# GRU gate biases moved into the PSUM accumulators, with ScalarE reading the gates from PSUM and the scratch tiles and semaphores rearranged to match

A Trainium2 kernel in raw Bass, reviewed for correctness before it was run.

## The reference

~~~python
import numpy as np
import jax
import jax.numpy as jnp
def _softmax(x, axis=-1):
    return jax.nn.softmax(x, axis=axis)
def _gelu(x):
    return jax.nn.gelu(x, approximate=True)
def _silu(x):
    return jax.nn.silu(x)
def _sigmoid(x):
    return jax.nn.sigmoid(x)
def _layernorm(x, axis=-1, eps=1e-05):
    m = jnp.mean(x, axis=axis, keepdims=True)
    v = jnp.var(x, axis=axis, keepdims=True)
    return (x - m) / jnp.sqrt(v + eps)
def _scatter_add(tgt, idx, src, axis=0):
    return tgt.at[idx].add(src)
def _segment_sum(src, seg, n):
    return jax.ops.segment_sum(src, seg, n)
kernel_name = 'mk_cond_resid_d2_seqx_r4_56b5e0'
def setup_inputs(seed: int=0):
    np.random.seed(seed)
    _w = jnp.asarray
    def _rec_inputs():
        import jax
        import jax.numpy as jnp
        _rk = jax.random.key(seed)
        x = -0.000125 + 0.9999 * jax.random.normal(jax.random.fold_in(_rk, 1), (128, 64, 512), jnp.float32)
        _lenS = 64 - jax.random.randint(jax.random.fold_in(_rk, 7), (128,), 0, max(1, 64 // 4) + 1, jnp.int32)
        _lenS2 = 64 - jax.random.randint(jax.random.fold_in(_rk, 8), (128,), 0, max(1, 64 // 4) + 1, jnp.int32)
        cond_2048 = 0.000782532 + 0.100527 * jax.random.normal(jax.random.fold_in(_rk, 11), (128, 512), jnp.float32)
        return (x, cond_2048)
    x, cond_2048 = _rec_inputs()
    def _L0_cond_setup():
        import jax, jax.numpy as jnp
        import numpy as np
        key = jax.random.key(seed)
        k1, k2, k3 = jax.random.split(key, 3)
        B, L, D, K = (4, 1024, 512, 4)
        x = jax.random.normal(k1, (B, L, D), dtype=jnp.float32)
        w = jax.random.normal(k2, (K, 1, D), dtype=jnp.float32) * 0.1
        b = jax.random.normal(k3, (D,), dtype=jnp.float32) * 0.1
        return {'x': x, 'w': w, 'b': b}
    _L0_cond_all = _L0_cond_setup()
    _L0_cond_in = {k: v for k, v in _L0_cond_all.items() if k in ('b',)}
    del _L0_cond_all
    def _L1_cond_setup():
        import jax, jax.numpy as jnp
        import numpy as np
        B, T, D = (16, 128, 512)
        key = jax.random.key(seed)
        k0, k1, k2, k3 = jax.random.split(key, 4)
        scale = 1.0 / np.sqrt(D)
        return {'initial_state': jax.random.normal(k0, (B, D), jnp.float32), 'inputs': jax.random.normal(k1, (B, T, D), jnp.float32), 'W_ih': jax.random.normal(k2, (D, 3 * D), jnp.float32) * scale, 'W_hh': jax.random.normal(k3, (D, 3 * D), jnp.float32) * scale, 'b_ih': jnp.zeros((3 * D,), jnp.float32), 'b_hh': jnp.zeros((3 * D,), jnp.float32)}
    _L1_cond_all = _L1_cond_setup()
    _L1_cond_in = {k: v for k, v in _L1_cond_all.items() if k in ('W_ih', 'W_hh', 'b_ih', 'b_hh')}
    del _L1_cond_all
    return {'x': x, 'cond_2048': cond_2048, 'L0_cond_b': _L0_cond_in['b'], 'L1_cond_W_ih': _L1_cond_in['W_ih'], 'L1_cond_W_hh': _L1_cond_in['W_hh'], 'L1_cond_b_ih': _L1_cond_in['b_ih'], 'L1_cond_b_hh': _L1_cond_in['b_hh']}
def reference(x, cond_2048, L0_cond_b, L1_cond_W_ih, L1_cond_W_hh, L1_cond_b_ih, L1_cond_b_hh):
    import jax
    import jax.numpy as jnp
    def _L0_cond_ref(x, w, b):
        import jax, jax.numpy as jnp
        import numpy as np
        K = w.shape[0]
        D = x.shape[-1]
        y = jax.lax.conv_general_dilated(x, w, window_strides=(1,), padding=[(K - 1, 0)], feature_group_count=D, dimension_numbers=('NWC', 'WIO', 'NWC'))
        return y + b
    def _L1_cond_ref(initial_state, inputs, W_ih, W_hh, b_ih, b_hh):
        import jax, jax.numpy as jnp
        import numpy as np
        B, T, D = (16, 128, 512)
        def cell(h, x):
            gi = x @ W_ih + b_ih
            gh = h @ W_hh + b_hh
            i_r, i_z, i_n = jnp.split(gi, 3, axis=-1)
            h_r, h_z, h_n = jnp.split(gh, 3, axis=-1)
            r = jax.nn.sigmoid(i_r + h_r)
            z = jax.nn.sigmoid(i_z + h_z)
            n = jnp.tanh(i_n + r * h_n)
            h_new = (1.0 - z) * n + z * h
            return (h_new, h_new)
        xs = jnp.swapaxes(inputs, 0, 1)
        _, hs = jax.lax.scan(cell, initial_state, xs)
        return jnp.swapaxes(hs, 0, 1)
    x = x + _L0_cond_ref(x, cond_2048[:, None, :], L0_cond_b)
    x = x + _L1_cond_ref(cond_2048, x, L1_cond_W_ih, L1_cond_W_hh, L1_cond_b_ih, L1_cond_b_hh)
    return x
_drawn_inputs = setup_inputs
def setup_inputs(seed=0):
    import zlib
    import numpy as np
    out = dict(_drawn_inputs(seed))
    spreads = {'L1_cond_b_ih': (0.0, 0.1), 'L1_cond_b_hh': (0.0, 0.272)}
    factors = {}
    for name, (base, spread) in spreads.items():
        noise = np.random.default_rng([zlib.crc32(name.encode()), seed]).standard_normal(out[name].shape)
        drawn = base * np.exp(spread * noise) if base else spread * noise
        out[name] = jnp.asarray(drawn.astype(out[name].dtype))
    for name, factor in factors.items():
        out[name] = (out[name] * factor).astype(out[name].dtype)
    return out
~~~

## The kernel before

This version passed the check below.

~~~python
from contextlib import ExitStack
import concourse.bass as bass
from concourse import mybir
P = 128
F32 = mybir.dt.float32
F32R = mybir.dt.float32r
ALU = mybir.AluOpType
ACT = mybir.ActivationFunctionType
KW = 4
RING = 4
SLICE = 32
PIECE = 8
BANK = 512
def conv_residual_gru(
    nc: bass.Bass,
    x: bass.AP,
    taps: bass.AP,
    conv_b: bass.AP,
    w_ih: bass.AP,
    w_hh: bass.AP,
    b_ih: bass.AP,
    b_hh: bass.AP,
    out: bass.AP,
):
    B, T, D = x.shape
    K = taps.shape[0]
    NG = w_ih.shape[1]
    assert B == P and 2 * T == P and NG == 3 * D and D == 4 * P == BANK and K >= T and taps.shape[1] == D
    KB = D // P
    CH = D // (2 * P)
    GROUPS = P // SLICE
    PIECES = SLICE // PIECE
    NPIECE = CH * GROUPS * PIECES
    QUAD = 32
    QUADS = P // QUAD
    BPAIRS = BANK // P
    NBANK = CH * P // BPAIRS
    PBANKS = PIECE // BPAIRS
    STRIPS = P // SLICE
    def x_strip(k, q):
        c, g = k // 2, k % 2 * 2 + q // 2
        return c * 2 * P + q % 2 * P + g * SLICE
    R, Z, N = 0, D, 2 * D
    GROUP_BANKS = NBANK // (CH * GROUPS)
    GCOLS = T * 2 * SLICE
    xres = nc.dram_tensor("xres", [2, KB, B, T, 2 * SLICE], F32, kind="Internal").ap()
    top = [2048]
    def place(name, cols, dtype=F32, parts=P):
        t = nc.alloc_sbuf_tensor_at(name, [parts, cols], dtype, offset=top[0])
        top[0] += cols * KW
        return t
    x0_at = top[0]
    x_sb = [place(f"x_sb{c}", B * P) for c in range(CH)]
    x1_at = x0_at + B * P * KW
    toep1_at = top[0]
    top[0] += T * P * KW
    diag_at = top[0]
    diag = [place(f"diag{n}", PIECE * P) for n in range(2)]
    conv_bias = place("conv_bias", D)
    ident = place("ident", P + T)
    window_at = top[0]
    window = place("window", P + T, F32R)
    in_matrix = place("in_matrix", T)
    taps_at = top[0]
    taps_hi, taps_lo = (place(n, CH * P, F32R) for n in ("taps_hi", "taps_lo"))
    toep0_at = top[0]
    top[0] = toep1_at
    toep_span = place("toep_span", (toep0_at - toep1_at) // KW + T * P)
    to_toep0 = (toep0_at - toep1_at) // KW
    toep = [toep_span[:, to_toep0:to_toep0 + T * P], toep_span[:, 0:T * P]]
    stage_at = top[0]
    stages = [place("stage0", GCOLS)]
    assert top[0] <= nc.SBUF_PARTITION_SIZE_BYTES - 64
    QUARTER = B // 4
    assert QUARTER * P == GCOLS
    top[0] = x1_at + 3 * GCOLS * KW
    stages.append(place("stage1", GCOLS))
    assert top[0] == toep1_at
    top[0] = toep0_at
    stages.append(place("stage2", GCOLS))
    assert T * P // 2 == GCOLS and GROUPS == 4
    top[0] = x0_at
    kept = place("kept", GROUPS * GCOLS)
    top[0] = x0_at + (GROUPS - 1) * GCOLS * KW
    stages.append(place("stage3", GCOLS))
    assert top[0] <= x1_at
    top[0] = stage_at
    taps_sb = place("taps_sb", CH * P)
    taps_plus = place("taps_plus", CH * P)
    lag0_row = place("lag0_row", 1)
    top[0] = taps_at
    h = place("h", D)
    assert top[0] <= toep0_at
    top[0] = window_at
    x0_stored = place("x0_stored", D // 2)
    assert top[0] <= taps_at
    top[0] = toep0_at
    raw = [place(f"w_{name}_raw", KB * NG) for name in ("ih", "hh")]
    assert top[0] <= stage_at + GCOLS * KW
    top[0] = x1_at
    hi, lo = [], []
    for name in ("ih", "hh"):
        hi.append(place(f"w_{name}_hi", KB * NG, F32R))
        lo.append(place(f"w_{name}_lo", KB * NG, F32R))
    assert top[0] <= diag_at
    top[0] = diag_at
    hT_hi, hT_lo, xT_hi, xT_lo = (place(n, D, F32R) for n in ("hT_hi", "hT_lo", "xT_hi", "xT_lo"))
    x0_kept = place("x0_kept", D // 2)
    assert top[0] <= diag_at + (2 * PIECE * P + D) * KW
    top[0] = toep0_at
    bias_ih, bias_hh, bias_rz = place("bias_ih", NG), place("bias_hh", NG), place("bias_rz", N)
    xT = place("xT", D)
    x_quads1, x_quads2, xt0 = place("x_quads1", D), place("x_quads2", D), place("xt0", D)
    assert top[0] <= toep0_at + KB * NG * KW
    out_t0, out_t1 = place("out_t0", D), place("out_t1", D)
    pre_r, pre_z, r, z, n_gate = (place(n, D) for n in ("pre_r", "pre_z", "r", "z", "n_gate"))
    new_h, new_x, reset_h, pre_n = (place(n, D) for n in ("new_h", "new_x", "reset_h", "pre_n"))
    h_less_n = place("h_less_n", D)
    assert top[0] <= stage_at + GCOLS * KW
    top[0] = x0_at
    xt1, xt2, xt3 = (place(f"xt{n}", D) for n in (1, 2, 3))
    x_quads0, x_quads3 = place("x_quads0", D), place("x_quads3", D)
    out_t2, out_t3 = place("out_t2", D), place("out_t3", D)
    assert top[0] <= x0_at + GCOLS * KW
    xt = [xt0, xt1, xt2, xt3]
    x_quads = [x_quads0, x_quads1, x_quads2, x_quads3]
    out_t = [out_t0, out_t1, out_t2, out_t3]
    def stage(g):
        if g >= GROUPS:
            return kept[:, (g - GROUPS) * GCOLS:(g - GROUPS + 1) * GCOLS]
        return stages[g][:, :]
    ctx = ExitStack()
    with ctx:
        bank = [ctx.enter_context(nc.psum_tensor(f"bank{n}", [P, BANK], F32)) for n in range(8)]
        ps_r, ps_z, ps_in, ps_hn, _, ps_hT = bank[:6]
        ps_x0 = (bank[4], ps_hn)
        def sem(name):
            return ctx.enter_context(nc.semaphore(name))
        taps_loaded = sem("taps_loaded")
        lag0_row_set = sem("lag0_row_set")
        taps_plus_ready = sem("taps_plus_ready")
        taps_hi_ready = sem("taps_hi_ready")
        taps_lo_ready = sem("taps_lo_ready")
        window_ready = sem("window_ready")
        in_matrix_set = sem("in_matrix_set")
        x_loaded = [sem(f"x_loaded{c}") for c in range(CH)]
        shift_done = sem("shift_done")
        toep_even_ready = sem("toep_even_ready")
        toep_odd_ready = sem("toep_odd_ready")
        bias_loaded = sem("bias_loaded")
        diag_zeroed = sem("diag_zeroed")
        ident_set = sem("ident_set")
        diag_ready = sem("diag_ready")
        conv_done = sem("conv_done")
        stage_ready = sem("stage_ready")
        xres_stored = [sem(f"xres_stored{g}") for g in range(CH * GROUPS)]
        group0_stored = [sem(f"group0_stored{n}") for n in range(2)]
        group1_stored = [sem(f"group1_stored{n}") for n in range(2)]
        early_stored = sem("early_stored")
        raw_loaded = [sem(f"raw_loaded_{name}") for name in ("ih", "hh")]
        w_hi_ready = sem("w_hi_ready")
        w_lo_ready = sem("w_lo_ready")
        w_lo_pool_ready = sem("w_lo_pool_ready")
        h0_loaded = sem("h0_loaded")
        x0_stored_loaded = sem("x0_stored_loaded")
        x0_kept_ready = sem("x0_kept_ready")
        bias_ih_loaded = sem("bias_ih_loaded")
        bias_hh_loaded = sem("bias_hh_loaded")
        bias_rz_ready = sem("bias_rz_ready")
        xt_loaded = [sem(f"xt_loaded{n}") for n in range(RING)]
        x_quads_loaded = [sem(f"x_quads_loaded{n}") for n in range(RING)]
        xT0_done = sem("xT0_done")
        xT0_hi_ready = sem("xT0_hi_ready")
        xT0_lo_ready = sem("xT0_lo_ready")
        xT_ready = sem("xT_ready")
        xT_hi_ready = sem("xT_hi_ready")
        xT_lo_ready = sem("xT_lo_ready")
        hT_done = sem("hT_done")
        hT_hi_ready = sem("hT_hi_ready")
        hT_lo_ready = sem("hT_lo_ready")
        gi_done = sem("gi_done")
        gh_r_done = sem("gh_r_done")
        gh_n_done = sem("gh_n_done")
        gh_z_done = sem("gh_z_done")
        new_x_ready = sem("new_x_ready")
        pre_r_ready = sem("pre_r_ready")
        r_ready = sem("r_ready")
        new_h_ready = sem("new_h_ready")
        reset_h_ready = sem("reset_h_ready")
        pre_n_ready = sem("pre_n_ready")
        n_ready = sem("n_ready")
        h_less_n_ready = sem("h_less_n_ready")
        pre_z_ready = sem("pre_z_ready")
        z_ready = sem("z_ready")
        z_part_ready = sem("z_part_ready")
        h_ready = sem("h_ready")
        out_ready = sem("out_ready")
        out_stored = [sem(f"out_stored{n}") for n in range(RING)]
        ROUNDS = T // RING
        assert T % RING == 0 and ROUNDS >= 3
        def rounds(eng, peel_first, body):
            if peel_first:
                for u in range(RING):
                    body(0, u)
            with eng.Fori(1 if peel_first else 0, ROUNDS - 1) as i:
                for u in range(RING):
                    body(i, u)
            for u in range(RING):
                body(ROUNDS - 1, u)
        def first(i, u):
            return not isinstance(i, bass.RuntimeValue) and i == 0 and u == 0
        def last(i, u):
            return not isinstance(i, bass.RuntimeValue) and i == ROUNDS - 1 and u == RING - 1
        def split_order(which):
            parts = [(k, g) for k in range(KB) for g in (R, Z, N)] if which == 0 else \
                    [(k, g) for g in (R, N, Z) for k in range(KB)]
            return [(k, g, slice(k * NG + g, k * NG + g + D)) for k, g in parts]
        def on_pool(which, k, g):
            return (k > 0 and g == N) if which == 0 else (k >= 2 and g == Z)
        def number(which, k, g):
            parts = [(w, kk, gg) for w in range(which + 1) for kk, gg, _ in split_order(w)]
            parts = parts[:parts.index((which, k, g)) + 1]
            return sum(on_pool(*part) == on_pool(which, k, g) for part in parts)
        LOW_DVE, LOW_POOL = number(1, 1, Z), number(1, KB - 1, Z)
        def low_weights(eng, which, cols):
            return eng.tensor_tensor(lo[which][:, cols], raw[which][:, cols],
                                     hi[which][:, cols].bitcast(F32), ALU.subtract)
        block = ctx.enter_context(nc.Block())
        def to_toeplitz(copy, u):
            first = toep_span[:, u * PIECE:(u + 1) * PIECE]
            both = bass.AP(first.tensor, first.offset,
                           [first.ap[0], [to_toep0, CH], [T * PIECE, P // PIECE], [1, PIECE]])
            return copy(both, bank[u % 8][:, 0:CH * P].rearrange("p (c n i) -> p c n i", c=CH, i=PIECE),
                        in_matrix[:, u:u + 1])
        def load_taps(eng, half):
            for_both = taps[K - T:K, :].rearrange("s (c h i) -> s h c i", c=CH, h=2)[:, half]
            eng.dma_start(taps_sb[half * T:(half + 1) * T, :].rearrange("s (c i) -> s c i", c=CH),
                          for_both).then_inc(taps_loaded, 16)
        def store_times(eng, g, u0, u1, done):
            columns = slice(u0 * 2 * SLICE, u1 * 2 * SLICE)
            eng.dma_start(xres[g % 2, g // 2, :, u0:u1, :].rearrange("b u e -> b (u e)"),
                         stage(g)[:, columns]).then_inc(done, 16)
        late_groups = range(GROUPS, CH * GROUPS)
        @block.sync
        def _(sp):
            def load_x(c, b0, b1):
                for half in range(2):
                    ch = (2 * c + half) * P
                    sp.dma_start(
                        x_sb[c][half * T:(half + 1) * T, b0 * P:b1 * P].rearrange("s (b i) -> s b i", i=P),
                        x[b0:b1, :, ch:ch + P].rearrange("b s i -> s b i"),
                    ).then_inc(x_loaded[c], 16)
            def store_group(g):
                sp.wait_ge(stage_ready, (g + 1) * GROUP_BANKS)
                sp.dma_start(xres[g % 2, g // 2].rearrange("b u e -> b (u e)"), stage(g)).then_inc(xres_stored[g], 16)
            load_taps(sp, 0)
            load_x(0, 0, B)
            load_x(1, 0, 3 * QUARTER)
            sp.wait_ge(stage_ready, GROUP_BANKS)
            store_times(sp, 0, 0, T // 2, group0_stored[0])
            sp.wait_ge(stage_ready, 2 * GROUP_BANKS)
            for n in range(2):
                store_times(sp, 1, n * T // 2, (n + 1) * T // 2, group1_stored[n])
            for n in range(2):
                sp.wait_ge(group1_stored[n], 16)
                load_x(1, 3 * QUARTER + n * QUARTER // 2, 3 * QUARTER + (n + 1) * QUARTER // 2)
            store_group(2)
            store_times(sp, 0, T // 2, T, group0_stored[1])
            store_group(3)
            sp.wait_ge(diag_ready, NPIECE // CH)
            sp.wait_ge(xres_stored[2], 16)
            def load_weights(which, w):
                for k in range(KB):
                    for q in range(STRIPS):
                        row = k * P + q * SLICE if which else x_strip(k, q)
                        sp.dma_start(raw[which][q * SLICE:(q + 1) * SLICE, k * NG:(k + 1) * NG],
                                     w[row:row + SLICE, :]).then_inc(raw_loaded[which], 16)
            load_weights(0, w_ih)
            def load_xt(u, back):
                for g in range(2):
                    sp.dma_start(
                        xt[u][:, :].rearrange("b (k g e) -> b g k e", k=KB, g=2)[:, g],
                        xres[g, :, :, bass.ds(back, 1), :].rearrange("k b o e -> b k (o e)"),
                    ).then_inc(xt_loaded[u], 16)
            def load_x_quads(u, back):
                for q in range(QUADS):
                    g, e = q // 2, q % 2 * SLICE
                    sp.dma_start(
                        x_quads[u][q * QUAD:(q + 1) * QUAD, :].rearrange("p (w a) -> p w a", a=SLICE),
                        xres[g, :, :, bass.ds(back, 1), e:e + SLICE].rearrange("k (Q p) o a -> p (k Q) (o a)", Q=QUADS),
                    ).then_inc(x_quads_loaded[u], 16)
            sp.dma_start(h[:, :], taps).then_inc(h0_loaded, 16)
            sp.wait_ge(xres_stored[3], 16)
            for n in range(2):
                sp.wait_ge(group0_stored[n], 16)
            for g in range(2):
                sp.dma_start(x0_stored[:, :].rearrange("b (k g e) -> b g k e", g=2, e=2 * SLICE)[:, g],
                             xres[g, 0:KB // CH, :, T - 1, :].rearrange("k b e -> b k e")).then_inc(x0_stored_loaded, 16)
            load_weights(1, w_hh)
            sp.wait_ge(w_lo_ready, number(0, KB - 1, Z))
            sp.wait_ge(w_lo_pool_ready, number(0, KB - 1, N))
            sp.dma_start(bias_ih[:, :], b_ih.partition_broadcast(P)).then_inc(bias_ih_loaded, 16)
            sp.wait_ge(early_stored, 16 * len(late_groups))
            load_x_quads(1, T - 2)
            sp.dma_start(bias_hh[:, :], b_hh.partition_broadcast(P)).then_inc(bias_hh_loaded, 16)
            load_xt(0, T - 1)
            load_x_quads(2, T - 3)
            for g in late_groups[:2]:
                store_times(sp, g, 0, T - RING, xres_stored[g])
            sp.wait_ge(xres_stored[GROUPS], 16)
            sp.wait_ge(x0_kept_ready, 1)
            load_x_quads(3, T - 4)
            for t in (1, 2, 3):
                load_xt(t, T - 1 - t)
            for g in late_groups[2:]:
                store_times(sp, g, 0, T - RING, xres_stored[g])
            for g in late_groups[1:]:
                sp.wait_ge(xres_stored[g], 16)
            def step(i, u):
                sp.wait_ge(out_ready, i * RING + u + 1)
                t = i * RING + u
                sp.dma_start(out[:, bass.ds(t, 1), :].rearrange("b o d -> b (o d)"),
                             out_t[u][:, :]).then_inc(out_stored[u], 16)
                if isinstance(i, bass.RuntimeValue) or i < ROUNDS - 1:
                    load_xt(u, T - 1 - RING - u - i * RING)
                    load_x_quads(u, T - 1 - RING - u - i * RING)
            rounds(sp, False, step)
            for u in range(RING):
                sp.wait_ge(out_stored[u], 16 * ROUNDS)
        @block.gpsimd
        def _(pool):
            def ones_where(out, base, pattern):
                return nc.gpsimd.affine_select(out=out, in_=out, compare_op=ALU.not_equal, fill=1.0, base=base,
                                               pattern=pattern, channel_multiplier=1)
            nc.gpsimd.memset(lag0_row[:, :], 0.0).then_inc(lag0_row_set, 1)
            for n in range(2):
                pool.wait_ge(lag0_row_set, n + 1)
                ones_where(lag0_row[:, :], 1 - (n + 1) * T, [[0, 1]]).then_inc(lag0_row_set, 1)
            nc.gpsimd.memset(ident[:, :], 0.0).then_inc(ident_set, 1)
            pool.wait_ge(ident_set, 1)
            ones_where(ident[:, :], 0, [[-1, P + T]]).then_inc(ident_set, 1)
            nc.gpsimd.memset(in_matrix[:, :], 1.0).then_inc(in_matrix_set, 1)
            pool.wait_ge(in_matrix_set, 1)
            nc.gpsimd.affine_select(out=in_matrix[0:T, :], in_=in_matrix[0:T, :], compare_op=ALU.is_ge, fill=0.0,
                                    base=T - 1, pattern=[[-1, T]], channel_multiplier=-1).then_inc(in_matrix_set, 1)
            pool.wait_ge(in_matrix_set, 2)
            for n in range(2):
                nc.gpsimd.memset(diag[n][:, :], 0.0).then_inc(diag_zeroed, 1)
            for which in range(2):
                for n, (k, g, cols) in enumerate(split_order(which)):
                    if on_pool(which, k, g):
                        pool.wait_ge(w_hi_ready, which * KB * 3 + n + 1)
                        low_weights(nc.gpsimd, which, cols).then_inc(w_lo_pool_ready, 1)
            pool.wait_ge(bias_ih_loaded, 16)
            pool.wait_ge(bias_hh_loaded, 16)
            pool.wait_ge(w_lo_pool_ready, LOW_POOL)
            pool.wait_ge(w_lo_ready, number(0, KB - 1, Z))
            for g in (R, Z):
                nc.gpsimd.tensor_tensor(bias_rz[:, g:g + D], bias_ih[:, g:g + D], bias_hh[:, g:g + D],
                                        ALU.add).then_inc(bias_rz_ready, 1)
        @block.scalar
        def _(act):
            load_taps(act, 1)
            act.dma_start(conv_bias[:, :], conv_b.partition_broadcast(P)).then_inc(bias_loaded, 16)
            act.wait_ge(ident_set, 2)
            nc.scalar.activation(window[:, :], ident[:, :], ACT.Copy).then_inc(window_ready, 1)
            act.wait_ge(taps_plus_ready, CH)
            nc.scalar.activation(taps_hi[:, :], taps_plus[:, :], ACT.Copy).then_inc(taps_hi_ready, 1)
            act.wait_ge(in_matrix_set, 2)
            for u in range(0, T, 2):
                act.wait_ge(shift_done, u + 1)
                to_toeplitz(lambda o, i, m: nc.scalar.activation(o, i, ACT.Identity, scale=m),
                            u).then_inc(toep_even_ready, 1)
            act.wait_ge(diag_zeroed, 2)
            for p in range(NPIECE):
                c, i0 = p // (NPIECE // CH), p % (NPIECE // CH) * PIECE
                if p == 0:
                    act.wait_ge(toep_even_ready, T // 2)
                    act.wait_ge(toep_odd_ready, T // 2)
                if p >= 2:
                    act.wait_ge(conv_done, (p - 1) * PBANKS)
                for half in range(2):
                    rows = slice(half * T, (half + 1) * T)
                    m = nc.scalar.activation(
                        diag[p % 2][rows, :].rearrange("s (i h u) -> s i h u", i=PIECE, h=2)[:, :, half, :],
                        toep[c][rows, i0 * T:(i0 + PIECE) * T].rearrange("s (u i) -> s i u", u=T), ACT.Copy)
                m.then_inc(diag_ready, 1)
            def x0_hi(half):
                cols = slice(half * D // 2, (half + 1) * D // 2)
                act.wait_ge(xT0_done, half + 1)
                nc.scalar.activation(xT_hi[:, cols], ps_x0[half][:, 0:D // 2], ACT.Copy).then_inc(xT0_hi_ready, 1)
            act.wait_ge(conv_done, NBANK)
            x0_hi(0)
            for which in range(2):
                act.wait_ge(raw_loaded[which], 16 * KB * STRIPS)
                for n, (k, g, cols) in enumerate(split_order(which)):
                    nc.scalar.activation(hi[which][:, cols], raw[which][:, cols], ACT.Copy).then_inc(w_hi_ready, 1)
                    if which == 0 and n == 2:
                        act.wait_ge(stage_ready, NBANK)
                        for late in late_groups:
                            store_times(act, late, T - RING, T, early_stored)
                    if which == 0 and n == 4:
                        x0_hi(1)
                    if which == 0 and n == 6:
                        act.wait_ge(hT_done, 1)
                        nc.scalar.activation(hT_hi[:, :], ps_hT[:, :], ACT.Copy).then_inc(hT_hi_ready, 1)
            def step(i, u):
                t = i * RING + u
                if not last(i, u):
                    act.wait_ge(gi_done, t + 1)
                    act.wait_ge(xT_ready, t + 1)
                    nc.scalar.activation(xT_hi[:, :], xT[:, :], ACT.Copy).then_inc(xT_hi_ready, 1)
                act.wait_ge(pre_r_ready, t + 1)
                nc.scalar.activation(r[:, :], pre_r[:, :], ACT.Sigmoid).then_inc(r_ready, 1)
                act.wait_ge(pre_n_ready, t + 1)
                nc.scalar.activation(n_gate[:, :], pre_n[:, :], ACT.Tanh).then_inc(n_ready, 1)
                act.wait_ge(pre_z_ready, t + 1)
                nc.scalar.activation(z[:, :], pre_z[:, :], ACT.Sigmoid).then_inc(z_ready, 1)
                if not last(i, u):
                    act.wait_ge(hT_done, t + 2)
                    nc.scalar.activation(hT_hi[:, :], ps_hT[:, :], ACT.Copy).then_inc(hT_hi_ready, 1)
            rounds(act, False, step)
        @block.vector
        def _(dve):
            dve.wait_ge(taps_loaded, 16 * 2)
            dve.wait_ge(lag0_row_set, 3)
            for c in range(CH):
                nc.vector.tensor_scalar(taps_plus[:, (1 - c) * P:(2 - c) * P], taps_sb[:, c * P:(c + 1) * P],
                                        lag0_row[:, 0:1], None, ALU.add).then_inc(taps_plus_ready, 1)
            dve.wait_ge(taps_hi_ready, 1)
            nc.vector.tensor_tensor(taps_lo[:, :], taps_plus[:, :], taps_hi[:, :].bitcast(F32),
                                    ALU.subtract).then_inc(taps_lo_ready, 1)
            dve.wait_ge(in_matrix_set, 2)
            for u in range(1, T, 2):
                dve.wait_ge(shift_done, u + 1)
                to_toeplitz(lambda o, i, m: nc.vector.tensor_scalar(o, i, m, None, ALU.mult),
                            u).then_inc(toep_odd_ready, 1)
            dve.wait_ge(bias_loaded, 16)
            def low_part(lo_out, full, hi_in, hi_ready, lo_ready, count):
                dve.wait_ge(hi_ready, count)
                nc.vector.tensor_tensor(lo_out[:, :], full[:, :], hi_in[:, :].bitcast(F32),
                                        ALU.subtract).then_inc(lo_ready, 1)
            for m in range(NBANK):
                g, i0 = m // GROUP_BANKS, m % GROUP_BANKS * BPAIRS
                c = g // GROUPS
                dve.wait_ge(conv_done, m + 1)
                if i0 == 0 and g == GROUPS - 1:
                    dve.wait_ge(conv_done, (g + 1) * GROUP_BANKS)
                if i0 == 0 and g == CH * GROUPS - 1:
                    dve.wait_ge(xres_stored[GROUPS - 1], 16)
                i1 = (g % GROUPS) * SLICE + i0
                bias = conv_bias[:, c * 2 * P:(c + 1) * 2 * P].rearrange("b (h i) -> b i h", h=2)
                nc.vector.tensor_tensor(
                    stage(g).rearrange("b (u h i) -> b i h u", h=2, i=SLICE)[:, i0:i0 + BPAIRS],
                    bank[m % 8][:, :].rearrange("b (i h u) -> b i h u", i=BPAIRS, h=2),
                    bias[:, i1:i1 + BPAIRS, :].unsqueeze(3).to_broadcast([P, BPAIRS, 2, T]),
                    ALU.add,
                ).then_inc(stage_ready, 1)
            dve.wait_ge(stage_ready, NBANK)
            nc.vector.tensor_copy(
                x0_kept[:, :].rearrange("b (g e) -> b g e", g=GROUPS),
                kept[:, :].rearrange("b (g u e) -> b g u e", g=GROUPS, u=T)[:, :, T - 1, :],
            ).then_inc(x0_kept_ready, 1)
            def x0_lo(half):
                cols = slice(half * D // 2, (half + 1) * D // 2)
                dve.wait_ge(xT0_hi_ready, half + 1)
                nc.vector.tensor_tensor(xT_lo[:, cols], ps_x0[half][:, 0:D // 2], xT_hi[:, cols].bitcast(F32),
                                        ALU.subtract).then_inc(xT0_lo_ready, 1)
            x0_lo(0)
            for which in range(2):
                for n, (k, g, cols) in enumerate(split_order(which)):
                    if not on_pool(which, k, g):
                        dve.wait_ge(w_hi_ready, which * KB * 3 + n + 1)
                        low_weights(nc.vector, which, cols).then_inc(w_lo_ready, 1)
                    if which == 0 and n == 4:
                        x0_lo(1)
                    if which == 0 and n == 8:
                        low_part(hT_lo, ps_hT, hT_hi, hT_hi_ready, hT_lo_ready, 1)
            def step(i, u):
                t = i * RING + u
                if not last(i, u):
                    nxt = (u + 1) % RING
                    dve.wait_ge(x_quads_loaded[nxt], 16 * QUADS * (i + 1))
                    if not first(i, u):
                        dve.wait_ge(xT_lo_ready, t)
                    nc.vector.transpose(xT[:, :], x_quads[nxt][:, :]).then_inc(xT_ready, 1)
                if first(i, u):
                    dve.wait_ge(bias_ih_loaded, 16)
                    dve.wait_ge(w_lo_pool_ready, LOW_POOL)
                dve.wait_ge(gi_done, t + 1)
                nc.vector.tensor_tensor(new_x[:, :], ps_in[:, :], bias_ih[:, N:NG], ALU.add).then_inc(new_x_ready, 1)
                if not last(i, u):
                    low_part(xT_lo, xT, xT_hi, xT_hi_ready, xT_lo_ready, t + 1)
                if first(i, u):
                    dve.wait_ge(bias_rz_ready, 1)
                dve.wait_ge(gh_r_done, t + 1)
                nc.vector.tensor_tensor(pre_r[:, :], ps_r[:, :], bias_rz[:, R:R + D], ALU.add).then_inc(pre_r_ready, 1)
                dve.wait_ge(gh_n_done, t + 1)
                nc.vector.tensor_tensor(new_h[:, :], ps_hn[:, :], bias_hh[:, N:NG], ALU.add).then_inc(new_h_ready, 1)
                dve.wait_ge(new_h_ready, t + 1)
                dve.wait_ge(r_ready, t + 1)
                nc.vector.tensor_tensor(reset_h[:, :], new_h[:, :], r[:, :], ALU.mult).then_inc(reset_h_ready, 1)
                dve.wait_ge(reset_h_ready, t + 1)
                nc.vector.tensor_tensor(pre_n[:, :], reset_h[:, :], new_x[:, :], ALU.add).then_inc(pre_n_ready, 1)
                if first(i, u):
                    dve.wait_ge(bias_rz_ready, 2)
                dve.wait_ge(gh_z_done, t + 1)
                nc.vector.tensor_tensor(pre_z[:, :], ps_z[:, :], bias_rz[:, Z:Z + D], ALU.add).then_inc(pre_z_ready, 1)
                dve.wait_ge(n_ready, t + 1)
                nc.vector.tensor_tensor(h_less_n[:, :], h[:, :], n_gate[:, :],
                                        ALU.subtract).then_inc(h_less_n_ready, 1)
                dve.wait_ge(h_less_n_ready, t + 1)
                dve.wait_ge(z_ready, t + 1)
                nc.vector.tensor_tensor(h_less_n[:, :], z[:, :], h_less_n[:, :], ALU.mult).then_inc(z_part_ready, 1)
                dve.wait_ge(z_part_ready, t + 1)
                nc.vector.tensor_tensor(h[:, :], n_gate[:, :], h_less_n[:, :], ALU.add).then_inc(h_ready, 1)
                dve.wait_ge(h_ready, t + 1)
                dve.wait_ge(xt_loaded[u], 32 * (i + 1))
                if isinstance(i, bass.RuntimeValue) or i > 0:
                    dve.wait_ge(out_stored[u], 16 * i)
                for c in range(CH):
                    m = nc.vector.tensor_tensor(
                        out_t[u][:, c * 2 * P:(c + 1) * 2 * P].rearrange("b (h g i) -> b h g i", h=2, g=GROUPS),
                        xt[u][:, c * 2 * P:(c + 1) * 2 * P].rearrange("b (g h i) -> b h g i", h=2, g=GROUPS),
                        h[:, c * 2 * P:(c + 1) * 2 * P].rearrange("b (h g i) -> b h g i", h=2, g=GROUPS),
                        ALU.add)
                m.then_inc(out_ready, 1)
                if not last(i, u):
                    low_part(hT_lo, ps_hT, hT_hi, hT_hi_ready, hT_lo_ready, t + 2)
            dve.wait_ge(h0_loaded, 16)
            dve.wait_ge(w_lo_ready, LOW_DVE)
            rounds(dve, True, step)
        @block.tensor
        def _(pe):
            pe.wait_ge(window_ready, 1)
            pe.wait_ge(taps_lo_ready, 1)
            for u in range(T):
                if u >= 8:
                    pe.wait_ge(toep_odd_ready if u % 2 else toep_even_ready, (u - 8) // 2 + 1)
                for part in (taps_hi, taps_lo):
                    mm = nc.tensor.matmul(bank[u % 8][:, 0:CH * P], window[:, u:u + P], part[:, :],
                                          start=part is taps_hi, stop=part is taps_lo)
                mm.then_inc(shift_done, 1)
            pe.wait_ge(toep_even_ready, T // 2)
            pe.wait_ge(toep_odd_ready, T // 2)
            for p in range(NPIECE):
                c, i0 = p // (NPIECE // CH), p % (NPIECE // CH) * PIECE
                if i0 == 0:
                    pe.wait_ge(x_loaded[c], 16 * 2 * (3 if c else 1))
                pe.wait_ge(diag_ready, p + 1)
                for j in range(PIECE):
                    m = (p * PIECE + j) // BPAIRS
                    if j % BPAIRS == 0 and m >= 8:
                        pe.wait_ge(stage_ready, m - 7)
                    mm = nc.tensor.matmul(
                        bank[m % 8][:, j % BPAIRS * P:(j % BPAIRS + 1) * P],
                        x_sb[c][:, :].rearrange("s (b i) -> s i b", b=B)[:, i0 + j, :],
                        diag[p % 2][:, j * P:(j + 1) * P], start=True, stop=True)
                    if j % BPAIRS == BPAIRS - 1:
                        mm.then_inc(conv_done, 1)
            def transpose(psum, done, block_of):
                for k in range(KB):
                    mm = nc.tensor.transpose(psum[:, k * P:(k + 1) * P], block_of(k), ident[:, 0:P])
                mm.then_inc(done, 1)
            def h_block(k):
                return h[:, k * P:(k + 1) * P]
            def block_product(psum, part_hi, part_lo, which, gate, k, start, stop):
                rows = slice(k * P, (k + 1) * P)
                cols = slice(k * NG + gate, k * NG + gate + D)
                for n, (a, w) in enumerate(((part_hi, hi), (part_hi, lo), (part_lo, hi))):
                    mm = nc.tensor.matmul(psum[:, :], a[:, rows], w[which][:, cols],
                                          start=start and n == 0, stop=stop and n == 2)
                return mm
            def product(psum, part_hi, part_lo, which, gate, start, stop):
                for k in range(KB):
                    mm = block_product(psum, part_hi, part_lo, which, gate, k,
                                       start and k == 0, stop and k == KB - 1)
                return mm
            def x_product(psum, gate, stop):
                return product(psum, xT_hi, xT_lo, 0, gate, True, stop)
            def h_product(psum, gate, start):
                return product(psum, hT_hi, hT_lo, 1, gate, start, True)
            def low_weights_ready(which, k, gate):
                pe.wait_ge(w_lo_pool_ready if on_pool(which, k, gate) else w_lo_ready, number(which, k, gate))
            def transpose_x0(half, x0):
                for k in range(KB // 2):
                    mm = nc.tensor.transpose(ps_x0[half][:, k * P:(k + 1) * P], x0[:, k * P:(k + 1) * P], ident[:, 0:P])
                mm.then_inc(xT0_done, 1)
            pe.wait_ge(ident_set, 2)
            pe.wait_ge(x0_stored_loaded, 32)
            pe.wait_ge(stage_ready, NBANK - 3)
            transpose_x0(0, x0_stored)
            pe.wait_ge(h0_loaded, 16)
            pe.wait_ge(stage_ready, NBANK - 2)
            transpose(ps_hT, hT_done, h_block)
            pe.wait_ge(stage_ready, NBANK)
            pe.wait_ge(x0_kept_ready, 1)
            transpose_x0(1, x0_kept)
            for k in range(KB):
                pe.wait_ge(xT0_lo_ready, k // 2 + 1)
                for psum, gate, stop in ((ps_r, R, False), (ps_z, Z, False), (ps_in, N, True)):
                    low_weights_ready(0, k, gate)
                    mm = block_product(psum, xT_hi, xT_lo, 0, gate, k, k == 0, stop and k == KB - 1)
            mm.then_inc(gi_done, 1)
            def weights_ready(i, u, gate):
                if first(i, u):
                    for k in range(KB):
                        low_weights_ready(1, k, gate)
            def step(i, u):
                t = i * RING + u
                pe.wait_ge(hT_lo_ready, t + 1)
                weights_ready(i, u, R)
                h_product(ps_r, R, False).then_inc(gh_r_done, 1)
                weights_ready(i, u, N)
                h_product(ps_hn, N, True).then_inc(gh_n_done, 1)
                weights_ready(i, u, Z)
                h_product(ps_z, Z, False).then_inc(gh_z_done, 1)
                if not last(i, u):
                    pe.wait_ge(xT_lo_ready, t + 1)
                    pe.wait_ge(pre_r_ready, t + 1)
                    x_product(ps_r, R, False)
                    pe.wait_ge(new_x_ready, t + 1)
                    x_product(ps_in, N, True)
                    pe.wait_ge(h_ready, t + 1)
                    transpose(ps_hT, hT_done, h_block)
                    pe.wait_ge(pre_z_ready, t + 1)
                    x_product(ps_z, Z, False).then_inc(gi_done, 1)
            rounds(pe, True, step)
_INS = ["x", "cond_2048", "L0_cond_b", "L1_cond_W_ih", "L1_cond_W_hh", "L1_cond_b_ih", "L1_cond_b_hh"]
_OUTS = [((128, 64, 512), "float32")]
def kernel(**inputs):
    import numpy as _np
    import concourse.bacc as _bacc
    from concourse import mybir as _mybir
    from concourse.bass_utils import run_bass_kernel_spmd as _run
    nc = _bacc.Bacc("TRN2", target_bir_lowering=False, num_devices=1, dynamic_dma_scratch_size=1024)
    arrays, args = {}, []
    for name in _INS:
        a = _np.ascontiguousarray(inputs[name])
        arrays[f"in_{name}_dram"] = a
        args.append(nc.dram_tensor(f"in_{name}_dram", a.shape, _mybir.dt.from_np(a.dtype), kind="ExternalInput").ap())
    for i, (shape, dtype) in enumerate(_OUTS):
        dt = _mybir.dt.from_np(_np.dtype(dtype))
        args.append(nc.dram_tensor(f"out_{i}_dram", shape, dt, kind="ExternalOutput").ap())
    conv_residual_gru(nc, *args)
    r = _run(nc, [arrays], core_ids=[0])
    return r.results[0]["out_0_dram"]
~~~

## The change

The change takes the four per-step bias additions off VectorE. After each gate's PSUM bank has been consumed, ScalarE writes that gate's bias into the bank, and the next step's matmuls accumulate onto it without a start flag, so the sigmoids and the `reset_h`/`pre_n` operations read PSUM directly. The first step has no seeded banks, so VectorE adds its biases in place in PSUM, counted by `first_bias_added`. The `pre_r`, `pre_z`, `new_h` and `new_x` tiles go away, and the Toeplitz shift matmuls are issued per channel half.

~~~diff
--- before.py
+++ after.py
@@ -112,10 +112,10 @@
     xT = place("xT", D)
     x_quads1, x_quads2, xt0 = place("x_quads1", D), place("x_quads2", D), place("xt0", D)
     assert top[0] <= toep0_at + KB * NG * KW
     out_t0, out_t1 = place("out_t0", D), place("out_t1", D)
-    pre_r, pre_z, r, z, n_gate = (place(n, D) for n in ("pre_r", "pre_z", "r", "z", "n_gate"))
-    new_h, new_x, reset_h, pre_n = (place(n, D) for n in ("new_h", "new_x", "reset_h", "pre_n"))
+    r, z, n_gate = (place(n, D) for n in ("r", "z", "n_gate"))
+    reset_h, pre_n = (place(n, D) for n in ("reset_h", "pre_n"))
     h_less_n = place("h_less_n", D)
     assert top[0] <= stage_at + GCOLS * KW
     top[0] = x0_at
     xt1, xt2, xt3 = (place(f"xt{n}", D) for n in (1, 2, 3))
@@ -181,17 +181,15 @@
         gi_done = sem("gi_done")
         gh_r_done = sem("gh_r_done")
         gh_n_done = sem("gh_n_done")
         gh_z_done = sem("gh_z_done")
-        new_x_ready = sem("new_x_ready")
-        pre_r_ready = sem("pre_r_ready")
+        first_bias_added = sem("first_bias_added")
+        bias_r_put, bias_z_put, bias_in_put, bias_hn_put = (sem(f"bias_{g}_put") for g in ("r", "z", "in", "hn"))
         r_ready = sem("r_ready")
-        new_h_ready = sem("new_h_ready")
         reset_h_ready = sem("reset_h_ready")
         pre_n_ready = sem("pre_n_ready")
         n_ready = sem("n_ready")
         h_less_n_ready = sem("h_less_n_ready")
-        pre_z_ready = sem("pre_z_ready")
         z_ready = sem("z_ready")
         z_part_ready = sem("z_part_ready")
         h_ready = sem("h_ready")
         out_ready = sem("out_ready")
@@ -403,21 +401,33 @@
                         x0_hi(1)
                     if which == 0 and n == 6:
                         act.wait_ge(hT_done, 1)
                         nc.scalar.activation(hT_hi[:, :], ps_hT[:, :], ACT.Copy).then_inc(hT_hi_ready, 1)
+            def put_bias(psum, bias, done):
+                nc.scalar.activation(psum[:, :], bias, ACT.Copy).then_inc(done, 1)
             def step(i, u):
                 t = i * RING + u
                 if not last(i, u):
                     act.wait_ge(gi_done, t + 1)
                     act.wait_ge(xT_ready, t + 1)
                     nc.scalar.activation(xT_hi[:, :], xT[:, :], ACT.Copy).then_inc(xT_hi_ready, 1)
-                act.wait_ge(pre_r_ready, t + 1)
-                nc.scalar.activation(r[:, :], pre_r[:, :], ACT.Sigmoid).then_inc(r_ready, 1)
+                act.wait_ge(gh_r_done, t + 1)
+                if first(i, u):
+                    act.wait_ge(first_bias_added, 2)
+                nc.scalar.activation(r[:, :], ps_r[:, :], ACT.Sigmoid).then_inc(r_ready, 1)
+                if not last(i, u):
+                    put_bias(ps_r, bias_rz[:, R:R + D], bias_r_put)
                 act.wait_ge(pre_n_ready, t + 1)
                 nc.scalar.activation(n_gate[:, :], pre_n[:, :], ACT.Tanh).then_inc(n_ready, 1)
-                act.wait_ge(pre_z_ready, t + 1)
-                nc.scalar.activation(z[:, :], pre_z[:, :], ACT.Sigmoid).then_inc(z_ready, 1)
-                if not last(i, u):
+                if not last(i, u):
+                    put_bias(ps_in, bias_ih[:, N:NG], bias_in_put)
+                act.wait_ge(gh_z_done, t + 1)
+                if first(i, u):
+                    act.wait_ge(first_bias_added, 4)
+                nc.scalar.activation(z[:, :], ps_z[:, :], ACT.Sigmoid).then_inc(z_ready, 1)
+                if not last(i, u):
+                    put_bias(ps_z, bias_rz[:, Z:Z + D], bias_z_put)
+                    put_bias(ps_hn, bias_hh[:, N:NG], bias_hn_put)
                     act.wait_ge(hT_done, t + 2)
                     nc.scalar.activation(hT_hi[:, :], ps_hT[:, :], ACT.Copy).then_inc(hT_hi_ready, 1)
             rounds(act, False, step)
         @block.vector
@@ -486,27 +496,28 @@
                     nc.vector.transpose(xT[:, :], x_quads[nxt][:, :]).then_inc(xT_ready, 1)
                 if first(i, u):
                     dve.wait_ge(bias_ih_loaded, 16)
                     dve.wait_ge(w_lo_pool_ready, LOW_POOL)
-                dve.wait_ge(gi_done, t + 1)
-                nc.vector.tensor_tensor(new_x[:, :], ps_in[:, :], bias_ih[:, N:NG], ALU.add).then_inc(new_x_ready, 1)
+                    dve.wait_ge(gi_done, 1)
+                    add_first_bias(ps_in, bias_ih[:, N:NG])
                 if not last(i, u):
                     low_part(xT_lo, xT, xT_hi, xT_hi_ready, xT_lo_ready, t + 1)
                 if first(i, u):
                     dve.wait_ge(bias_rz_ready, 1)
-                dve.wait_ge(gh_r_done, t + 1)
-                nc.vector.tensor_tensor(pre_r[:, :], ps_r[:, :], bias_rz[:, R:R + D], ALU.add).then_inc(pre_r_ready, 1)
+                    dve.wait_ge(gh_r_done, 1)
+                    add_first_bias(ps_r, bias_rz[:, R:R + D])
+                    dve.wait_ge(gh_n_done, 1)
+                    add_first_bias(ps_hn, bias_hh[:, N:NG])
+                    dve.wait_ge(first_bias_added, 3)
                 dve.wait_ge(gh_n_done, t + 1)
-                nc.vector.tensor_tensor(new_h[:, :], ps_hn[:, :], bias_hh[:, N:NG], ALU.add).then_inc(new_h_ready, 1)
-                dve.wait_ge(new_h_ready, t + 1)
                 dve.wait_ge(r_ready, t + 1)
-                nc.vector.tensor_tensor(reset_h[:, :], new_h[:, :], r[:, :], ALU.mult).then_inc(reset_h_ready, 1)
+                nc.vector.tensor_tensor(reset_h[:, :], ps_hn[:, :], r[:, :], ALU.mult).then_inc(reset_h_ready, 1)
                 dve.wait_ge(reset_h_ready, t + 1)
-                nc.vector.tensor_tensor(pre_n[:, :], reset_h[:, :], new_x[:, :], ALU.add).then_inc(pre_n_ready, 1)
+                nc.vector.tensor_tensor(pre_n[:, :], ps_in[:, :], reset_h[:, :], ALU.add).then_inc(pre_n_ready, 1)
                 if first(i, u):
                     dve.wait_ge(bias_rz_ready, 2)
-                dve.wait_ge(gh_z_done, t + 1)
-                nc.vector.tensor_tensor(pre_z[:, :], ps_z[:, :], bias_rz[:, Z:Z + D], ALU.add).then_inc(pre_z_ready, 1)
+                    dve.wait_ge(gh_z_done, 1)
+                    add_first_bias(ps_z, bias_rz[:, Z:Z + D])
                 dve.wait_ge(n_ready, t + 1)
                 nc.vector.tensor_tensor(h_less_n[:, :], h[:, :], n_gate[:, :],
                                         ALU.subtract).then_inc(h_less_n_ready, 1)
                 dve.wait_ge(h_less_n_ready, t + 1)
@@ -526,8 +537,10 @@
                         ALU.add)
                 m.then_inc(out_ready, 1)
                 if not last(i, u):
                     low_part(hT_lo, ps_hT, hT_hi, hT_hi_ready, hT_lo_ready, t + 2)
+            def add_first_bias(psum, bias):
+                nc.vector.tensor_tensor(psum[:, :], psum[:, :], bias, ALU.add).then_inc(first_bias_added, 1)
             dve.wait_ge(h0_loaded, 16)
             dve.wait_ge(w_lo_ready, LOW_DVE)
             rounds(dve, True, step)
         @block.tensor
@@ -537,10 +550,13 @@
             for u in range(T):
                 if u >= 8:
                     pe.wait_ge(toep_odd_ready if u % 2 else toep_even_ready, (u - 8) // 2 + 1)
                 for part in (taps_hi, taps_lo):
-                    mm = nc.tensor.matmul(bank[u % 8][:, 0:CH * P], window[:, u:u + P], part[:, :],
-                                          start=part is taps_hi, stop=part is taps_lo)
+                    for c in range(CH):
+                        mm = nc.tensor.matmul(bank[u % 8][:, c * P:(c + 1) * P], window[:, u:u + P],
+                                              part[:, c * P:(c + 1) * P],
+                                              start=part is taps_hi and c == 0,
+                                              stop=part is taps_lo and c == CH - 1, skip_group_check=True)
                 mm.then_inc(shift_done, 1)
             pe.wait_ge(toep_even_ready, T // 2)
             pe.wait_ge(toep_odd_ready, T // 2)
             for p in range(NPIECE):
@@ -568,17 +584,17 @@
                 rows = slice(k * P, (k + 1) * P)
                 cols = slice(k * NG + gate, k * NG + gate + D)
                 for n, (a, w) in enumerate(((part_hi, hi), (part_hi, lo), (part_lo, hi))):
                     mm = nc.tensor.matmul(psum[:, :], a[:, rows], w[which][:, cols],
-                                          start=start and n == 0, stop=stop and n == 2)
+                                          start=start and n == 0, stop=stop and n == 2, skip_group_check=True)
                 return mm
             def product(psum, part_hi, part_lo, which, gate, start, stop):
                 for k in range(KB):
                     mm = block_product(psum, part_hi, part_lo, which, gate, k,
                                        start and k == 0, stop and k == KB - 1)
                 return mm
             def x_product(psum, gate, stop):
-                return product(psum, xT_hi, xT_lo, 0, gate, True, stop)
+                return product(psum, xT_hi, xT_lo, 0, gate, False, stop)
             def h_product(psum, gate, start):
                 return product(psum, hT_hi, hT_lo, 1, gate, start, True)
             def low_weights_ready(which, k, gate):
                 pe.wait_ge(w_lo_pool_ready if on_pool(which, k, gate) else w_lo_ready, number(which, k, gate))
@@ -611,20 +627,22 @@
                 pe.wait_ge(hT_lo_ready, t + 1)
                 weights_ready(i, u, R)
                 h_product(ps_r, R, False).then_inc(gh_r_done, 1)
                 weights_ready(i, u, N)
-                h_product(ps_hn, N, True).then_inc(gh_n_done, 1)
+                if not first(i, u):
+                    pe.wait_ge(bias_hn_put, t)
+                h_product(ps_hn, N, first(i, u)).then_inc(gh_n_done, 1)
                 weights_ready(i, u, Z)
                 h_product(ps_z, Z, False).then_inc(gh_z_done, 1)
                 if not last(i, u):
                     pe.wait_ge(xT_lo_ready, t + 1)
-                    pe.wait_ge(pre_r_ready, t + 1)
+                    pe.wait_ge(bias_r_put, t + 1)
                     x_product(ps_r, R, False)
-                    pe.wait_ge(new_x_ready, t + 1)
+                    pe.wait_ge(bias_in_put, t + 1)
                     x_product(ps_in, N, True)
                     pe.wait_ge(h_ready, t + 1)
                     transpose(ps_hT, hT_done, h_block)
-                    pe.wait_ge(pre_z_ready, t + 1)
+                    pe.wait_ge(bias_z_put, t + 1)
                     x_product(ps_z, Z, False).then_inc(gi_done, 1)
             rounds(pe, True, step)
 _INS = ["x", "cond_2048", "L0_cond_b", "L1_cond_W_ih", "L1_cond_W_hh", "L1_cond_b_ih", "L1_cond_b_hh"]
 _OUTS = [((128, 64, 512), "float32")]
~~~

## The check

The check is the build for the chip, then a run in the instruction-level simulator with its race detector on. The run must end, and the outputs must be finite and agree with the reference within bounds. The ways it can end:

A. it passes
B. a data race: two accesses to the same memory (SBUF, PSUM or DRAM) that nothing orders, a PSUM bank conflict among them
C. a semaphore race: a wait that different increments can meet, or an increment or clear that is not ordered with a wait and can change what the wait sees
D. deadlock or hang: instructions wait on each other for ever, whether the build finds the cycle, the simulator stops, or the run times out
E. NaN or inf turns up in an output or on the way
F. wrong values: finite, but they differ from the reference by more than the check allows
G. a read of memory that was never written or still holds another tile's data, or an access out of bounds
H. the build refuses the kernel: no space, an operand or instruction that the hardware rules do not allow, or a check of the builder such as low-precision accumulation
I. the chip stops the program with an error

## The review, before the run

**First step, `ps_r` and `ps_z` (least trusted).** The prelude starts these banks without a bias. VectorE adds it in place after `dve.wait_ge(gh_r_done, 1)`, through `add_first_bias(ps_r, bias_rz[:, R:R + D])`. The count in `first_bias_added` runs `ps_in` 1, `ps_r` 2, `ps_hn` 3, `ps_z` 4.

ScalarE is meant to hold back with `if first(i, u): act.wait_ge(first_bias_added, 2)`, and with 4 before the z sigmoid. But `first` is `not isinstance(i, bass.RuntimeValue) and i == 0 and u == 0`, and ScalarE still runs `rounds(act, False, step)`. With `peel_first` false, no body is emitted with a Python `i == 0`. Trip 0 is inside `eng.Fori(0, ROUNDS - 1)`, where `i` is a RuntimeValue. The only Python-valued round is `ROUNDS - 1` = 15. `first` is therefore false in every body ScalarE emits, and neither wait exists in its program.

At t = 0 ScalarE is left with `act.wait_ge(gh_r_done, t + 1)`, the same increment that releases VectorE's add. Its earlier waits, `gi_done` 1 and `xT_ready` 1, come before that add. The sigmoid's read of bank 0 is unordered with VectorE's read-modify-write of bank 0. `put_bias(ps_r, ...)` follows at once and also overlaps it. The Trainium skill's PSUM page calls two engines on one bank and quadrant a collision.

Bank 1 repeats the fault. ScalarE reads `ps_z` after `gh_z_done` 1, while VectorE adds to it after that same count. `pre_n_ready` 1 precedes the `ps_z` add and orders nothing. VectorE and PE do peel (`rounds(dve, True, step)`, `rounds(pe, True, step)`), so their first-step branches are emitted.

**`ps_hn`, `ps_in` in step 0.** VectorE adds both and then reads them behind `dve.wait_ge(first_bias_added, 3)`. ScalarE re-seeds them only after `pre_n_ready` 1. Safe.

**Steady state.** `ps_r` goes from sigmoid to `put_bias` in order on one engine; PE waits for `bias_r_put` t+1. `ps_in` and `ps_hn` are seeded after `pre_n_ready` t+1, so VectorE has read them. PE waits for `bias_in_put` t+1, and for `bias_hn_put` t on the next trip. `ps_z` is guarded by `bias_z_put` t+1. VectorE reads `ps_in` after `gh_n_done` t+1, which PE issues after that x product. Every put is skipped on the last step, as are the waits for `bias_r_put`, `bias_in_put` and `bias_z_put`, while the wait for `bias_hn_put` is skipped on the first, 63 of each, and no cycle appears.

**Written bits.** A full 512-column matmul with start has touched each gate bank: the k = 0 prelude products, and `h_product(ps_hn, N, first(i, u))`. ScalarE writes leave the bits alone, so later start-free products add to the seeded bias. The seeds are fp32 into fp32 PSUM.

**Toeplitz split.** Start on c = 0 clears the bits of the whole 2 KiB bank, so the c = 1 high part overwrites and the low parts accumulate. This needs the bank-wide clear the PSUM page states.

**Moved scratch.** `r` now sits at raw_hh columns 1024–1536 (k = 0, N). ScalarE's `xT_ready` 1 follows VectorE's wait for `LOW_DVE`, so the reads of `raw` there are over. `h_less_n` lands on columns 3584–4096 (k = 2, Z), a Pool part, and VectorE waits for `LOW_POOL`. `reset_h` and `pre_n` are also VectorE parts. The allocation only shrinks.

**Other.** `xT_lo` is rewritten after `xT_hi_ready`, which follows `gi_done`. `add_first_bias` is defined before `rounds` is called. The semaphore count grows by one. Each VectorE instruction has at most one PSUM tensor input.

A: 2%, B: 92%, C: 1%, D: 1%, E: 0.5%, F: 2%, G: 0.5%, H: 1%, I: 0%.

Forecast: B

## The result

The version failed with a data race.

~~~text
RaceCondition: Single-core race (core 0)
WRITE(bank0) without proper synchronization with prior op READ(bank0) which is Activation instruction #133, but this WRITE is only synchronized with Activation instructions through #129.
Prior Instruction I-617 : ACT Activation wait:S[gh_r_done]>=R[Activation_tmp_611] out=[dt.float32@r_90_set:[[512, 128], [1, 512]]] in=[dt.float32@bank0_set:[[512, 128], [1, 512]], 0, 1, 0] func=ActivationFunctionType.Sigmoid  update:S[r_ready]++1
Current Instruction I-618 : ACT Activation out=[dt.float32@bank0_set:[[512, 128], [1, 512]]] in=[dt.float32@bias_rz_83_set:[[1024, 128], [1, 512]], 0, 1, 0] func=ActivationFunctionType.Copy  update:S[bias_r_put]++1
~~~

## The repair

A later version passed the same check. Against the failing version:

~~~diff
--- before.py
+++ after.py
@@ -415,6 +415,7 @@
                     act.wait_ge(first_bias_added, 2)
                 nc.scalar.activation(r[:, :], ps_r[:, :], ACT.Sigmoid).then_inc(r_ready, 1)
                 if not last(i, u):
+                    act.wait_ge(r_ready, t + 1)
                     put_bias(ps_r, bias_rz[:, R:R + D], bias_r_put)
                 act.wait_ge(pre_n_ready, t + 1)
                 nc.scalar.activation(n_gate[:, :], pre_n[:, :], ACT.Tanh).then_inc(n_ready, 1)
@@ -425,11 +426,12 @@
                     act.wait_ge(first_bias_added, 4)
                 nc.scalar.activation(z[:, :], ps_z[:, :], ACT.Sigmoid).then_inc(z_ready, 1)
                 if not last(i, u):
+                    act.wait_ge(z_ready, t + 1)
                     put_bias(ps_z, bias_rz[:, Z:Z + D], bias_z_put)
                     put_bias(ps_hn, bias_hh[:, N:NG], bias_hn_put)
                     act.wait_ge(hT_done, t + 2)
                     nc.scalar.activation(hT_hi[:, :], ps_hT[:, :], ACT.Copy).then_inc(hT_hi_ready, 1)
-            rounds(act, False, step)
+            rounds(act, True, step)
         @block.vector
         def _(dve):
             dve.wait_ge(taps_loaded, 16 * 2)
~~~

## Which parts matter

Each of these was run through the same check:

- only the part of the repair at lines 418 to 418 (from `put_bias(ps_r, bias_rz[:, R:R + D], bias_r_put)`) of the failing version: failed with a data race ("RaceCondition: Single-core race (core 0) / READ(bias_rz_83) without proper synchronization with prior op WRITE(bias_rz_83) which is Pool instruction #20, but this READ is only synchronized with Pool instructions through #17. / Prior Instruction I-394 :  PL TensorTensor wait:S[w_lo_ready]>=9 out=[dt.float32@bias_rz_83_set:[[1024, 128], [1, 512]]] in=[dt.float32@bias_ih_81_set:[[1536, 128], [1, 512]], dt.float32@bias_hh_82_set:[[1536, 128], [1, 512]]] op=AluOpType.add  update:S[bias_rz_ready]++1")
- only the part of the repair at lines 428 to 428 (from `put_bias(ps_z, bias_rz[:, Z:Z + D], bias_z_put)`) of the failing version: failed with a data race, as before
- only the part of the repair at lines 432 to 432 (from `rounds(act, False, step)`) of the failing version: failed with a data race, as before
- the repair without its part at lines 418 to 418 (from `put_bias(ps_r, bias_rz[:, R:R + D], bias_r_put)`) of the failing version: failed with a data race, as before
- the repair without its part at lines 428 to 428 (from `put_bias(ps_z, bias_rz[:, Z:Z + D], bias_z_put)`) of the failing version: failed with a data race, as before
- the repair without its part at lines 432 to 432 (from `rounds(act, False, step)`) of the failing version: failed with a data race ("RaceCondition: Single-core race (core 0) / READ(bias_rz_83) without proper synchronization with prior op WRITE(bias_rz_83) which is Pool instruction #20, but this READ is only synchronized with Pool instructions through #17. / Prior Instruction I-394 :  PL TensorTensor wait:S[w_lo_ready]>=9 out=[dt.float32@bias_rz_83_set:[[1024, 128], [1, 512]]] in=[dt.float32@bias_ih_81_set:[[1536, 128], [1, 512]], dt.float32@bias_hh_82_set:[[1536, 128], [1, 512]]] op=AluOpType.add  update:S[bias_rz_ready]++1")

## Why

**The reported fault.** In ScalarE's `step`, two adjacent lines touch bank 0. `nc.scalar.activation(r[:, :], ps_r[:, :], ACT.Sigmoid).then_inc(r_ready, 1)` reads it. `put_bias(ps_r, bias_rz[:, R:R + D], bias_r_put)` then overwrites it with no wait between them. The printed pair is exactly this: I-617 is the Sigmoid and I-618 is the Copy, which carries no wait.

For this pair the check does not count ScalarE's program order as synchronization. Here it credits ScalarE only with what semaphores have told it.

The numbers fit the first step:

- `xT_ready` 1 comes from VectorE after `dve.wait_ge(w_lo_ready, LOW_DVE)`.
- The last VectorE part in that count is k = 1, gate Z of `w_hh`, which waited for `w_hi_ready` 22.
- After that conversion ScalarE issues two more (k = 2 and k = 3 of Z), the `xT_hi` copy and the sigmoid. That is four instructions, and 133 − 4 = 129, the "#129" of the message.

Bank 1 has the same shape: the `z` sigmoid reads `ps_z`, and `put_bias(ps_z, ...)` follows with no wait.

**The second fault.** `rounds(act, False, step)` emits trip 0 inside the `Fori`. There `i` is a RuntimeValue, so `first(i, u)` is false and both waits on `first_bias_added` are missing from ScalarE's program.

One consequence is shown. With only the line 418 repair, the check stops at a READ of `bias_rz` not ordered after Pool's WRITE. The printed Pool add carries `w_lo_ready>=9`, the wait directly before the R add, so the read is the one in `put_bias(ps_r, ...)`. Nothing else on ScalarE's path to that read waits for `bias_rz`. VectorE waits for `bias_rz_ready`, but ScalarE would learn of that only through `first_bias_added`.

A further consequence follows from the code. The first sigmoid and VectorE's `add_first_bias(ps_r, ...)` are both released by `gh_r_done` 1. No printed message names that pair, and the same holds for `ps_z`.

**The repair.**

- `act.wait_ge(r_ready, t + 1)` holds the overwrite of bank 0 until the sigmoid has completed.
- `act.wait_ge(z_ready, t + 1)` does the same for bank 1.
- `rounds(act, True, step)` emits the first step with a Python `i == 0`, so the waits for 2 and 4 exist. They order ScalarE after VectorE's in-place adds and, through VectorE's `bias_rz_ready` waits, after Pool's writes.

All three parts are needed. Each alone fails with a race, and so does the repair without any one of them. The messages for leaving out line 418 or line 428 are not printed, so bank 1 rests on the code together with that failure. Each part adds a real ordering and does not merely quiet the check.

`ps_in` and `ps_hn` need no such wait. VectorE reads them, and ScalarE writes them only after `pre_n_ready`.

The Toeplitz split, the dropped start flags, `skip_group_check` and the moved scratch tiles are untouched by the repair, which passes with them in place.

## On a chip

For the reported pair nothing shown settles it: the Trainium skill's ScalarE page says back-to-back ACTIVATEs overlap by about 93 ns, but no page shows a later ScalarE write overtaking an earlier ScalarE read. The missing first-step waits could do harm by the code, since the sigmoid may run before its bias is added and `put_bias` may copy a `bias_rz` that Pool has not written. If ScalarE and VectorE overlap on bank 0 or bank 1, the PSUM page describes wrong reads, dropped writes and a `PSUM_COLLISION` error.

## The review in hindsight

The letter was right, and the step that decided it was seeing that ScalarE's `rounds(act, False, step)` never emits a body where `first` is true. The runs confirm this as a real fault: without line 432 the repair still fails.

It was not the fault reported first, and the review had declared that one safe: "`ps_r` goes from sigmoid to `put_bias` in order on one engine". This assumed that program order on ScalarE orders a read before the next instruction's write. The kernel itself showed otherwise. VectorE waits on its own semaphore, `dve.wait_ge(xT_lo_ready, t)`, before `nc.vector.transpose` overwrites the `xT` that its earlier `low_part` read. The new bank 0 and bank 1 writes have no such line.

The review also traced the missing waits only to the PSUM banks. It never asked what orders ScalarE's new reads of `bias_rz` after Pool's writes, which is the consequence a run printed.

## What to carry to other kernels

When an engine is made to overwrite a buffer it has just read, look for a wait that covers the read's completion, or an explicit drain, because this check did not accept ScalarE's program order for such a pair. When a wait sits under a test for the first trip, check for each engine separately that its loop is emitted so that the test can be true. When an operand gains a reader on another engine, find the chain of waits from its writer to that reader as well as the one for the output.
